# Mixing stage of the second graph layer: product accumulation split between Scalar, Vector and GpSimd, and group preparation moved one group earlier

A Trainium2 kernel in raw Bass, reviewed for correctness before it was run.

## The reference

~~~python
import numpy as np
import jax
import jax.numpy as jnp
def _softmax(x, axis=-1):
    return jax.nn.softmax(x, axis=axis)
def _gelu(x):
    return jax.nn.gelu(x, approximate=True)
def _silu(x):
    return jax.nn.silu(x)
def _sigmoid(x):
    return jax.nn.sigmoid(x)
def _layernorm(x, axis=-1, eps=1e-05):
    m = jnp.mean(x, axis=axis, keepdims=True)
    v = jnp.var(x, axis=axis, keepdims=True)
    return (x - m) / jnp.sqrt(v + eps)
def _scatter_add(tgt, idx, src, axis=0):
    return tgt.at[idx].add(src)
def _segment_sum(src, seg, n):
    return jax.ops.segment_sum(src, seg, n)
kernel_name = 'mk_adj_preln_d2_adj_r2_9c2e24'
def setup_inputs(seed: int=0):
    np.random.seed(seed)
    _w = jnp.asarray
    def _rec_inputs():
        import jax
        import jax.numpy as jnp
        _gk = jax.random.key(seed)
        x = -0.0005207 + 1.001 * jax.random.normal(jax.random.fold_in(_gk, 1), (4096, 128), jnp.float32)
        _w = (1.0 + jnp.arange(4096, dtype=jnp.float32)) ** (-0.5)
        _w = _w / _w.mean()
        _pij = jnp.clip(0.00390625 * _w[:, None] * _w[None, :], 0.0, 1.0)
        _a = jax.random.uniform(jax.random.fold_in(_gk, 2), (4096, 4096)) < _pij
        _a = jnp.logical_or(_a, jnp.eye(4096, dtype=bool))
        _af = _a.astype(jnp.float32)
        _af = _af * jax.random.uniform(jax.random.fold_in(_gk, 3), (4096, 4096), jnp.float32, 0.05, 1)
        adj = _af
        return (x, adj)
    x, adj = _rec_inputs()
    def _L0_gnn_setup():
        import jax, jax.numpy as jnp
        import numpy as np
        N = 4096
        D_IN = 128
        D_OUT = 128
        key = jax.random.key(seed)
        k1, k2, k3 = jax.random.split(key, 3)
        input = jax.random.normal(k1, (N, D_IN), dtype=jnp.float32)
        adjacencyMatrix = jax.random.uniform(k2, (N, N), dtype=jnp.float32)
        W = jax.random.normal(k3, (D_OUT, D_IN), dtype=jnp.float32) * (1.0 / np.sqrt(D_IN))
        return {'input': input, 'adjacencyMatrix': adjacencyMatrix, 'W': W}
    _L0_gnn_all = _L0_gnn_setup()
    _L0_gnn_in = {k: v for k, v in _L0_gnn_all.items() if k in ('W',)}
    del _L0_gnn_all
    def _L1_gnn_setup():
        import jax, jax.numpy as jnp
        import numpy as np
        N = 10000
        D = 128
        F = 128
        K = F // 8
        key = jax.random.key(seed)
        k1, k2, k3, k4, k5 = jax.random.split(key, 5)
        h = jax.random.normal(k1, (N, D), dtype=jnp.float32)
        adj = jax.random.uniform(k2, (N, N), dtype=jnp.float32)
        W1 = jax.random.normal(k3, (D, K), dtype=jnp.float32) * 0.05
        W2 = jax.random.normal(k4, (K, D, F), dtype=jnp.float32) * 0.05
        b = jax.random.normal(k5, (K, F), dtype=jnp.float32) * 0.05
        return {'h': h, 'adj': adj, 'W1': W1, 'W2': W2, 'b': b}
    _L1_gnn_all = _L1_gnn_setup()
    _L1_gnn_in = {k: v for k, v in _L1_gnn_all.items() if k in ('W1', 'W2', 'b')}
    del _L1_gnn_all
    return {'x': x, 'adj': adj, 'L0_gnn_W': _L0_gnn_in['W'], 'L1_gnn_W1': _L1_gnn_in['W1'], 'L1_gnn_W2': _L1_gnn_in['W2'], 'L1_gnn_b': _L1_gnn_in['b']}
def reference(x, adj, L0_gnn_W, L1_gnn_W1, L1_gnn_W2, L1_gnn_b):
    import jax
    import jax.numpy as jnp
    def _L0_gnn_ref(input, adjacencyMatrix, W):
        import jax, jax.numpy as jnp
        import numpy as np
        N = 4096
        D_IN = 128
        D_OUT = 128
        d_inv_sqrt = jnp.sum(adjacencyMatrix, axis=1) ** (-0.5)
        A_norm = adjacencyMatrix * d_inv_sqrt[:, None] * d_inv_sqrt[None, :]
        h = A_norm @ input
        return h @ W.T
    def _L1_gnn_ref(h, adj, W1, W2, b):
        import jax, jax.numpy as jnp
        import numpy as np
        N = 10000
        D = 128
        F = 128
        K = F // 8
        node = h @ W1
        hw = jnp.einsum('nc,kcf->nkf', h, W2)
        x = jnp.einsum('nk,nkf->nf', node, hw)
        x = adj @ x
        x = x + node @ b
        return jax.nn.relu(x)
    h = jnp.maximum(_layernorm(x, axis=-1), 0.0)
    x = x + _L0_gnn_ref(h, adj, L0_gnn_W)
    h = jnp.maximum(_layernorm(x, axis=-1), 0.0)
    x = x + _L1_gnn_ref(h, adj, L1_gnn_W1, L1_gnn_W2, L1_gnn_b)
    return x
_drawn_inputs = setup_inputs
def setup_inputs(seed=0):
    import zlib
    import numpy as np
    out = dict(_drawn_inputs(seed))
    spreads = {}
    factors = {}
    for name, (base, spread) in spreads.items():
        noise = np.random.default_rng([zlib.crc32(name.encode()), seed]).standard_normal(out[name].shape)
        drawn = base * np.exp(spread * noise) if base else spread * noise
        out[name] = jnp.asarray(drawn.astype(out[name].dtype))
    for name, factor in factors.items():
        out[name] = (out[name] * factor).astype(out[name].dtype)
    return out
~~~

## The kernel before

This version passed the check below.

~~~python
from contextlib import ExitStack
import concourse.bass as bass
from concourse import mybir
P = 128
ALU = mybir.AluOpType
ACT = mybir.ActivationFunctionType
F32 = mybir.dt.float32
F32R = mybir.dt.float32r
class Steps:
    def __init__(self, sem, base=0):
        self.sem, self.base, self.n = sem, base, 0
    def inc(self, instruction):
        instruction.then_inc(self.sem, 1)
        self.n += 1
    def wait(self, eng):
        eng.wait_ge(self.sem, self.base + self.n)
def two_graph_layers(nc, x_in, adj, adj_t, w_t, w1, w2, b, out):
    N, F = x_in.shape
    K = w1.shape[1]
    T = N // P
    CH = 512
    NC = N // CH
    G = CH // P
    R = 4
    KQ = CH // F
    Q = K // KQ
    UJ = 4
    NU = T // UJ
    EPS = 1e-5
    assert F == P and NC == 8 and NU == 8 and T % R == 0
    with ExitStack() as ctx:
        def sb(name, shape, dtype=F32):
            return ctx.enter_context(nc.sbuf_tensor(name, shape, dtype))
        def sem(name):
            return ctx.enter_context(nc.semaphore(name))
        def alloc(stack, name, shape, dtype=F32):
            return stack.enter_context(nc.sbuf_tensor(name, shape, dtype))
        xs = sb("xs", [P, N])
        prop_t = sb("prop_t", [P, N])
        node_t = prop_t[0:K, :]
        w2_raw = prop_t[:, 0:K * F]
        part_blk = sb("part_blk", [P, 2, P])
        feat = sb("feat", [P, 2, F])
        w_ts = sb("w_ts", [P, F])
        w1_raw = sb("w1_raw", [P, K])
        bs = sb("bs", [K, F])
        ident = sb("ident", [P, P])
        ones = sb("ones", [P, 2])
        eps = sb("eps", [P, 1])
        zero = sb("zero", [P, 1])
        stats = sb("stats", [P, T, 6])
        tmp = sb("tmp", [P, 5, T])
        ln = sb("ln", [P, T, 2])
        natsum = sb("natsum", [P, T])
        rows = sb("rows", [P, T])
        root = sb("root", [P, T])
        dnew = sb("dnew", [P, 2])
        deg = sb("deg", [P, T])
        coef = sb("coef", [P, 2, 2])
        ln2 = sb("ln2", [P, G, 2])
        node = sb("node", [P, 2, G * K])
        act2 = sb("act2", [P, 2, CH])
        with ExitStack() as early:
            w2_hi = alloc(early, "w2_hi", [P, K * F], F32R)
            w2_lo = alloc(early, "w2_lo", [P, K * F], F32R)
            w1_hi = alloc(early, "w1_hi", [P, P], F32R)
            w1_lo = alloc(early, "w1_lo", [P, P], F32R)
            prop_g = alloc(early, "prop_g", [P, CH])
            h2 = alloc(early, "h2", [P, CH])
            h2_hi = alloc(early, "h2_hi", [P, 2, CH], F32R)
            h2_lo = alloc(early, "h2_lo", [P, 2, CH], F32R)
            prods = alloc(early, "prods", [P, 2, 2 * KQ * F])
            accs = alloc(early, "accs", [P, 2, 2, F])
            sums = alloc(early, "sums", [P, 2, F])
        adj_hi = sb("adj_hi", [P, 2, UJ * CH], F32R)
        adj_lo = sb("adj_lo", [P, 2, UJ * CH], F32R)
        stage_2 = 2 * K * F + 2 * P + 6 * CH + 4 * KQ * F + 6 * F
        sb("rest_of_stage_2_buffers", [P, stage_2 - 4 * UJ * CH])
        with ExitStack() as early:
            pieces = alloc(early, "pieces", [P, (R + 2) * N])
            part = alloc(early, "part", [P, N])
        ring = [pieces[:, s * N:(s + 1) * N] for s in range(R)]
        nat = [pieces[:, (R + s) * N:(R + s + 1) * N] for s in range(2)]
        units = sb("units", [P, NU * UJ * CH])
        unit = [units[:, s * UJ * CH:(s + 1) * UJ * CH] for s in range(NU)]
        mixed_hi = sb("mixed_hi", [P, N], F32R)
        mixed_lo = sb("mixed_lo", [P, N], F32R)
        ps = [ctx.enter_context(nc.psum_tensor(f"ps{i}", [P, CH], F32)) for i in range(8)]
        tail, psrow = ps[7], ps[7][:, 0:1]
        ps_y, ps_t, ps_node, ps_node_t = ps[4], ps[5], ps[6], ps[7]
        def scalar_banks(t):
            return [0] if t % 2 == 0 else [0, 1]
        s_x = sem("x_landed")
        s_w = sem("weights_landed")
        s_nat = [sem(f"nat_landed{i}") for i in range(2)]
        s_ring = [sem(f"strip_landed{i}") for i in range(R)]
        s_unit = [sem(f"unit_landed{i}") for i in range(NU)]
        s_const = sem("constants_set")
        s_natsum = sem("natural_part_summed")
        s_part = sem("part_block_ready")
        s_strip_read = sem("strip_read_by_vector")
        s_tail = sem("tail_product_ready")
        s_tail_added = sem("tail_added")
        s_rowps = sem("rowsum_in_psum")
        s_rows = sem("rowsum_ready")
        s_root = sem("root_ready")
        s_coef = sem("coefficients_ready")
        s_feat = sem("features_ready")
        s_step = sem("step_multiplied")
        s_v = sem("vector_steps")
        s_var = sem("variance_ready")
        s_std = sem("std_ready")
        s_evac = sem("propagated_out_of_psum_by_scalar")
        s_evacv = sem("propagated_out_of_psum_by_vector")
        s_pg = sem("propagated_group_copied")
        s_y = sem("y_ready")
        s_x1 = sem("x1_ready")
        s_passed = sem("scalar_wait_passed")
        s_var2 = sem("variance2_ready")
        s_std2 = sem("std2_ready")
        s_ln2 = sem("ln2_ready")
        s_h2 = sem("h2_ready")
        s_tr = sem("h2_transposed")
        s_h2t = sem("h2t_copied")
        s_nodeps = sem("node_in_psum")
        s_node = sem("node_copied")
        s_node_t = sem("node_t_copied")
        s_prod = sem("mix_products_ready")
        s_bank = [sem(f"mix_bank_read{q}") for q in range(Q)]
        s_prods = sem("scalar_products_ready")
        s_accs = sem("vector_sums_ready")
        s_pool = sem("pool_steps")
        s_sum = sem("tile_mixed")
        s_mix_hi = sem("mixed_hi_ready")
        s_mixed = sem("mixed_ready")
        s_w_split = sem("weights_hi_ready")
        s_w_lo = sem("weights_lo_ready")
        s_h2t_lo = sem("h2t_lo_ready")
        s_hi = sem("unit_hi_ready")
        s_lo = sem("unit_lo_ready")
        s_pass = sem("pool_wait_passed")
        s_um = sem("unit_multiplied")
        s_relu = sem("chunk_activated")
        s_back = sem("chunk_transposed_back")
        s_res = sem("chunk_result_ready")
        s_out = sem("result_stored")
        block = ctx.enter_context(nc.Block())
        adj_u = adj_t.rearrange("(u j p) i -> u p j i", j=UJ, p=P)
        def tile(buf, t):
            return buf[:, t * P:(t + 1) * P]
        def at(buf, start, size):
            return buf[:, bass.ds(start, size)]
        @block.sync
        def _(sp):
            def load_rows(k):
                if k >= 2:
                    sp.wait_ge(s_natsum, k - 1)
                sp.dma_start(nat[k % 2][:, 0:N - k * P], adj[k * P:(k + 1) * P, k * P:N]).then_inc(s_nat[k % 2], 16)
            load_rows(0)
            sp.dma_start(xs[:, :].rearrange("p (t f) -> p t f", f=F),
                         x_in.rearrange("(t p) f -> p t f", p=P)).then_inc(s_x, 16)
            for k in range(T):
                if k >= R:
                    sp.wait_ge(s_step, k - R + 1)
                    sp.wait_ge(s_strip_read, k - R + 1)
                sp.dma_start(ring[k % R], adj_t[k * P:(k + 1) * P, :]).then_inc(s_ring[k % R], 16)
                if k + 1 < T:
                    load_rows(k + 1)
            def load_unit(c, u):
                sp.dma_start(unit[u].rearrange("p (j i) -> p j i", j=UJ),
                             adj_u[u][:, :, bass.ds(c * CH, CH)]).then_inc(s_unit[u], 16)
            sp.wait_ge(s_step, T)
            sp.wait_ge(s_strip_read, T)
            for u in range(NU):
                load_unit(0, u)
            with sp.Fori(1, NC) as c:
                for u in range(NU):
                    sp.wait_ge(s_lo, c * NU + (u + 1 - NU))
                    load_unit(c, u)
            sp.wait_ge(s_out, 16 * NC)
        @block.gpsimd
        def _(pool):
            nc.gpsimd.memset(eps[:, :], EPS).then_inc(s_const, 1)
            nc.gpsimd.memset(zero[:, :], 0.0).then_inc(s_const, 1)
            nc.gpsimd.memset(w1_hi[:, K:P].bitcast(F32), 0.0).then_inc(s_const, 1)
            nc.gpsimd.memset(w1_lo[:, K:P].bitcast(F32), 0.0).then_inc(s_const, 1)
            nc.gpsimd.memset(ones[:, :], 1.0).then_inc(s_const, 1)
            nc.gpsimd.memset(ident[:, :], 0.0).then_inc(s_const, 1)
            pool.wait_ge(s_const, 6)
            nc.gpsimd.affine_select(out=ident[:, :], in_=ident[:, :], compare_op=ALU.not_equal, fill=1.0, base=0,
                                    pattern=[[-1, P]], channel_multiplier=1).then_inc(s_const, 1)
            def merge(g, t, step):
                idx = g * G + t
                p, a = prods[:, t % 2, :], accs[:, t % 2, :, :]
                pool.wait_ge(s_accs, idx + 1)
                step.inc(nc.gpsimd.tensor_tensor(a[:, 0, :], a[:, 0, :], a[:, 1, :], ALU.add))
                pool.wait_ge(s_prods, idx + 1)
                n = len(scalar_banks(t)) * KQ
                while n > 1:
                    n //= 2
                    step.inc(nc.gpsimd.tensor_tensor(p[:, 0:n * F], p[:, 0:n * F], p[:, n * F:2 * n * F], ALU.add))
                    step.wait(pool)
                nc.gpsimd.tensor_tensor(sums[:, t % 2, :], a[:, 0, :], p[:, 0:F], ALU.add).then_inc(s_sum, 1)
                pool.wait_ge(s_mix_hi, idx + 1)
                pool.sem_inc(s_pass, 1)
                dst = bass.ds(g * CH + t * P, P)
                nc.gpsimd.tensor_tensor(mixed_lo[:, dst], sums[:, t % 2, :], mixed_hi[:, dst].bitcast(F32),
                                        ALU.subtract).then_inc(s_mixed, 1)
            with pool.Fori(0, NC) as g:
                per = sum(1 + (len(scalar_banks(t)) * KQ).bit_length() - 1 for t in range(G))
                step = Steps(s_pool, g * per)
                for t in range(G):
                    merge(g, t, step)
                assert step.n == per
        @block.scalar
        def _(act):
            act.dma_start(w_ts[:, :], w_t).then_inc(s_w, 16)
            act.dma_start(w1_raw[:, :], w1).then_inc(s_w, 16)
            act.dma_start(bs[:, :], b).then_inc(s_w, 16)
            act.dma_start(w2_raw.rearrange("c (k f) -> c k f", f=F), w2.rearrange("k c f -> c k f")).then_inc(s_w, 16)
            act.wait_ge(s_const, 7)
            def sum_rows(k):
                n = N - k * P
                act.wait_ge(s_nat[k % 2], 16 * (k // 2 + 1))
                nc.scalar.activation(nat[k % 2][:, 0:n], nat[k % 2][:, 0:n], ACT.Copy,
                                     accum_out=natsum[:, k:k + 1]).then_inc(s_natsum, 1)
            act.wait_ge(s_var, 1)
            nc.scalar.activation(tmp[:, 0, :], tmp[:, 4, :], ACT.Sqrt, bias=zero[:, 0:1]).then_inc(s_std, 1)
            sum_rows(0)
            for k in range(T):
                act.wait_ge(s_rows, k + 1)
                nc.scalar.activation(root[:, k:k + 1], rows[:, k:k + 1], ACT.Sqrt,
                                     bias=zero[:, 0:1]).then_inc(s_root, 1)
                act.wait_ge(s_coef, k + 1)
                if k >= 2:
                    act.wait_ge(s_step, k - 1)
                nc.scalar.activation(feat[:, k % 2, :], tile(xs, k), ACT.Relu, scale=coef[:, k % 2, 0:1],
                                     bias=coef[:, k % 2, 1:2]).then_inc(s_feat, 1)
                if k + 1 < T:
                    sum_rows(k + 1)
                if k == T // 2:
                    act.wait_ge(s_w, 64)
                    nc.scalar.activation(w2_hi[:, :], w2_raw, ACT.Copy).then_inc(s_w_split, 1)
                    nc.scalar.activation(w1_hi[:, 0:K], w1_raw[:, :], ACT.Copy).then_inc(s_w_split, 1)
            act.wait_ge(s_w_lo, 2)
            act.wait_ge(s_step, T)
            for c in range(0, NC - 1, 2):
                nc.scalar.activation(prop_t[:, c * CH:(c + 1) * CH], ps[c][:, :], ACT.Copy).then_inc(s_evac, 1)
            act.wait_ge(s_evac, 4)
            act.wait_ge(s_evacv, 3)
            act.wait_ge(s_tail_added, T)
            def pass_wait(semaphore, value):
                act.wait_ge(semaphore, value)
                act.sem_inc(s_passed, 1)
            def copy_group(g, first=False):
                if not first:
                    pass_wait(s_y, g)
                nc.scalar.activation(prop_g[:, :], at(prop_t, g * CH, CH), ACT.Copy).then_inc(s_pg, 1)
            def std(g):
                act.wait_ge(s_var2, g + 1)
                nc.scalar.activation(tmp[:, 0, 0:G], tmp[:, 4, 0:G], ACT.Sqrt, bias=zero[:, 0:1]).then_inc(s_std2, 1)
            def normed(g, first=False):
                if not first:
                    act.wait_ge(s_tr, g)
                pass_wait(s_ln2, g + 1)
                for t in range(G):
                    nc.scalar.activation(tile(h2, t), at(xs, g * CH + t * P, P), ACT.Relu, scale=ln2[:, t, 0:1],
                                         bias=ln2[:, t, 1:2]).then_inc(s_h2, 1)
            def high_part(g, par, slot_used=True):
                act.wait_ge(s_tr, g + 1)
                if slot_used:
                    act.wait_ge(s_prod, (g - 1) * (Q * G))
                nc.scalar.activation(h2_hi[:, par, :], ps_t[:, :], ACT.Copy).then_inc(s_h2t, 1)
            def copy_node_t(g):
                pass_wait(s_nodeps, g + 1)
                nc.scalar.activation(node_t[:, bass.ds(g * CH, CH)], ps_node_t[0:K, :], ACT.Copy).then_inc(s_node_t, 1)
            def products(g, par, t, first=False):
                if not first:
                    act.wait_ge(s_sum, g * G + (t - 1))
                act.wait_ge(s_node, g + 1)
                for q in scalar_banks(t):
                    act.wait_ge(s_prod, g * (Q * G) + (t * Q + q + 1))
                    for kk in range(KQ):
                        k = q * KQ + kk
                        ins = nc.scalar.activation(prods[:, t % 2, k * F:(k + 1) * F], ps[q][:, kk * F:(kk + 1) * F],
                                                   ACT.Copy, scale=node[:, par, t * K + k:t * K + k + 1])
                    ins.then_inc(s_bank[q], 1)
                act.wait_ge(s_bank[q], q_uses(g, t))
                act.sem_inc(s_prods, 1)
            def mix_high(g, t):
                pass_wait(s_sum, g * G + (t + 1))
                nc.scalar.activation(mixed_hi[:, bass.ds(g * CH + t * P, P)], sums[:, t % 2, :],
                                     ACT.Copy).then_inc(s_mix_hi, 1)
            def q_uses(g, t):
                return g * G + (t + 1)
            def group(g, par, first=False, last=False, slot_used=True):
                if not last:
                    copy_group(g + 1)
                products(g, par, 0, first)
                if not first:
                    mix_high(g - 1, G - 1)
                products(g, par, 1, first)
                mix_high(g, 0)
                if not last:
                    std(g + 1)
                products(g, par, 2)
                mix_high(g, 1)
                if not last:
                    normed(g + 1)
                    high_part(g + 1, 1 - par, slot_used)
                products(g, par, 3)
                mix_high(g, 2)
                if not last:
                    copy_node_t(g + 1)
            copy_group(0, first=True)
            std(0)
            normed(0, first=True)
            high_part(0, 0, slot_used=False)
            copy_node_t(0)
            group(0, 0, first=True, slot_used=False)
            group(1, 1)
            with act.Fori(1, NC // 2 - 1) as it:
                group(it * 2, 0)
                group(it * 2 + 1, 1)
            group(NC - 2, 0)
            group(NC - 1, 1, last=True)
            mix_high(NC - 1, G - 1)
            act.wait_ge(s_prod, Q * T)
            act.wait_ge(s_mixed, T)
            def activate(c, h):
                act.wait_ge(s_um, c * NU + NU)
                nc.scalar.activation(act2[:, h, :], ps[h][:, :], ACT.Relu).then_inc(s_relu, 1)
            def store(c):
                act.wait_ge(s_res, c + 1)
                act.dma_start(out.rearrange("(t p) f -> p t f", p=P)[:, bass.ds(c * G, G), :],
                              at(xs, c * CH, CH).rearrange("p (t f) -> p t f", f=F)).then_inc(s_out, 16)
            def chunk(c, h, first=False):
                for u in range(NU):
                    if not (first and u < 2):
                        act.wait_ge(s_um, c * NU + (u - 1))
                    act.wait_ge(s_unit[u], c * 16 + 16)
                    nc.scalar.activation(adj_hi[:, u % 2, :], unit[u], ACT.Copy).then_inc(s_hi, 1)
                    if u == 1 and not first:
                        activate(c - 1, 1 - h)
                    if u == 5 and not first:
                        store(c - 1)
            chunk(0, 0, first=True)
            chunk(1, 1)
            with act.Fori(1, NC // 2) as it:
                chunk(it * 2, 0)
                chunk(it * 2 + 1, 1)
            activate(NC - 1, 1)
            store(NC - 1)
        @block.vector
        def _(dve):
            v = Steps(s_v)
            def then(instruction, step):
                step.inc(instruction)
                step.wait(dve)
            def variance(st, n, step):
                total, gap, sq, var = tmp[:, 1, 0:n], tmp[:, 2, 0:n], tmp[:, 3, 0:n], tmp[:, 4, 0:n]
                step.inc(nc.vector.tensor_tensor(total, st[:, 0:n, 1], st[:, 0:n, 4], ALU.add))
                step.inc(nc.vector.tensor_tensor(gap, st[:, 0:n, 1], st[:, 0:n, 4], ALU.subtract))
                then(nc.vector.tensor_tensor(sq, st[:, 0:n, 2], st[:, 0:n, 5], ALU.add), step)
                then(nc.vector.tensor_scalar(sq, sq, 1.0 / F, EPS, ALU.mult, ALU.add), step)
                then(nc.vector.tensor_tensor(gap, gap, gap, ALU.mult), step)
                return nc.vector.scalar_tensor_tensor(out=var, in0=gap, scalar=0.25, in1=sq, op0=ALU.mult, op1=ALU.add)
            def inverse_root(square, rt, dst, s, step):
                then(nc.vector.reciprocal(dst, rt), step)
                then(nc.vector.tensor_tensor(s, dst, dst, ALU.mult), step)
                then(nc.vector.tensor_tensor(s, s, square, ALU.mult), step)
                then(nc.vector.tensor_scalar(s, s, -0.5, 1.5, ALU.mult, ALU.add), step)
                then(nc.vector.tensor_tensor(dst, dst, s, ALU.mult), step)
            def ln_scales(n, dst, step):
                rstd = tmp[:, 0, 0:n]
                inverse_root(tmp[:, 4, 0:n], tmp[:, 0, 0:n], tmp[:, 2, 0:n], tmp[:, 3, 0:n], step)
                rstd = tmp[:, 2, 0:n]
                step.inc(nc.vector.tensor_copy(dst[:, 0:n, 0], rstd))
                return nc.vector.scalar_tensor_tensor(out=dst[:, 0:n, 1], in0=tmp[:, 1, 0:n], scalar=-0.5, in1=rstd,
                                                      op0=ALU.mult, op1=ALU.mult)
            dve.wait_ge(s_x, 16)
            for t in range(T):
                v.inc(nc.vector.bn_stats(stats[:, t, :], tile(xs, t)))
            v.wait(dve)
            variance(stats, T, v).then_inc(s_var, 1)
            dve.wait_ge(s_std, 1)
            then(ln_scales(T, ln, v), v)
            def degree(k):
                dve.wait_ge(s_natsum, k + 1)
                if k == 0:
                    nc.vector.tensor_copy(rows[:, 0:1], natsum[:, 0:1]).then_inc(s_rows, 1)
                else:
                    dve.wait_ge(s_rowps, k)
                    nc.vector.tensor_tensor(rows[:, k:k + 1], psrow, natsum[:, k:k + 1], ALU.add).then_inc(s_rows, 1)
                dve.wait_ge(s_root, k + 1)
                inverse_root(rows[:, k:k + 1], root[:, k:k + 1], deg[:, k:k + 1], dnew[:, 0:1], v)
                if k >= 2:
                    dve.wait_ge(s_feat, k - 1)
                nc.vector.tensor_scalar(coef[:, k % 2, :], ln[:, k, :], deg[:, k:k + 1], None,
                                        ALU.mult).then_inc(s_coef, 1)
            degree(0)
            tail_sum = prop_t[:, N - CH:N]
            for k in range(T):
                strip = ring[k % R]
                dve.wait_ge(s_ring[k % R], 16 * (k // R + 1))
                if k + 1 < T:
                    if k == 0:
                        ins = nc.vector.tensor_copy(part_blk[:, 1, :], tile(strip, 1))
                    else:
                        v.wait(dve)
                        if k >= 2:
                            dve.wait_ge(s_rowps, k - 1)
                        ins = nc.vector.tensor_tensor(part_blk[:, (k + 1) % 2, :], tile(part, k + 1),
                                                      tile(strip, k + 1), ALU.add)
                    ins.then_inc(s_part, 1)
                if k + 2 < T:
                    rest = slice((k + 2) * P, N)
                    if k == 0:
                        v.inc(nc.vector.tensor_copy(part[:, rest], strip[:, rest]))
                    else:
                        v.inc(nc.vector.tensor_tensor(part[:, rest], part[:, rest], strip[:, rest], ALU.add))
                dve.wait_ge(s_tail, k + 1)
                if k == 0:
                    nc.vector.tensor_copy(tail_sum, tail[:, :]).then_inc(s_tail_added, 1)
                else:
                    dve.wait_ge(s_tail_added, k)
                    nc.vector.tensor_tensor(tail_sum, tail_sum, tail[:, :], ALU.add).then_inc(s_tail_added, 1)
                v.wait(dve)
                dve.wait_ge(s_part, min(k + 1, T - 1))
                dve.sem_inc(s_strip_read, 1)
                if k + 1 < T:
                    degree(k + 1)
                if k == T // 2 + 1:
                    dve.wait_ge(s_w_split, 2)
                    nc.vector.tensor_tensor(w2_lo[:, :], w2_raw, w2_hi[:, :].bitcast(F32),
                                            ALU.subtract).then_inc(s_w_lo, 1)
                    nc.vector.tensor_tensor(w1_lo[:, 0:K], w1_raw[:, :], w1_hi[:, 0:K].bitcast(F32),
                                            ALU.subtract).then_inc(s_w_lo, 1)
            dve.wait_ge(s_step, T)
            for c in range(1, NC - 1, 2):
                nc.vector.tensor_copy(prop_t[:, c * CH:(c + 1) * CH], ps[c][:, :]).then_inc(s_evacv, 1)
            def prep_x1(g, step):
                dve.wait_ge(s_y, g + 1)
                for t in range(G):
                    xt = at(xs, g * CH + t * P, P)
                    step.inc(nc.vector.scalar_tensor_tensor(out=xt, in0=tile(ps_y, t), scalar=at(deg, g * G + t, 1),
                                                            in1=xt, op0=ALU.mult, op1=ALU.add))
                step.wait(dve)
                dve.sem_inc(s_x1, 1)
                for t in range(G):
                    step.inc(nc.vector.bn_stats(stats[:, t, :], at(xs, g * CH + t * P, P)))
                step.wait(dve)
                variance(stats, G, step).then_inc(s_var2, 1)
            def prep_ln(g, step):
                dve.wait_ge(s_std2, g + 1)
                then(ln_scales(G, ln2, step), step)
                dve.sem_inc(s_ln2, 1)
            def prep_node(g, par):
                dve.wait_ge(s_h2t, g + 1)
                nc.vector.tensor_tensor(h2_lo[:, par, :], ps_t[:, :], h2_hi[:, par, :].bitcast(F32),
                                        ALU.subtract).then_inc(s_h2t_lo, 1)
            def copy_node(g, par):
                dve.wait_ge(s_nodeps, g + 1)
                nc.vector.tensor_copy(node[:, par, :], ps_node[:, 0:G * K]).then_inc(s_node, 1)
            def combine(g, par, t, step, first=False):
                idx = g * G + t
                if not first:
                    dve.wait_ge(s_sum, idx - 1)
                dve.wait_ge(s_node, g + 1)
                n = 0
                for q in range(Q):
                    if q in scalar_banks(t):
                        continue
                    dve.wait_ge(s_prod, g * (Q * G) + (t * Q + q + 1))
                    for kk in range(KQ):
                        k = q * KQ + kk
                        src = ps[q][:, kk * F:(kk + 1) * F]
                        nd = node[:, par, t * K + k:t * K + k + 1]
                        acc = accs[:, t % 2, n % 2, :]
                        if n < 2:
                            step.inc(nc.vector.tensor_scalar(acc, src, nd, None, ALU.mult))
                        else:
                            dve.wait_ge(step.sem, step.base + (step.n - 1))
                            step.inc(nc.vector.scalar_tensor_tensor(out=acc, in0=src, scalar=nd, in1=acc,
                                                                    op0=ALU.mult, op1=ALU.add))
                        n += 1
                    if q < Q - 1:
                        dve.wait_ge(step.sem, step.base + step.n)
                        dve.sem_inc(s_bank[q], 1)
                step.wait(dve)
                dve.sem_inc(s_bank[Q - 1], 1)
                dve.sem_inc(s_accs, 1)
            def group(g, par, step, first=False, last=False):
                combine(g, par, 0, step, first)
                if not last:
                    prep_x1(g + 1, step)
                combine(g, par, 1, step, first)
                if not last:
                    prep_ln(g + 1, step)
                combine(g, par, 2, step)
                if not last:
                    prep_node(g + 1, 1 - par)
                combine(g, par, 3, step)
                if not last:
                    copy_node(g + 1, 1 - par)
            prep_x1(0, v)
            prep_ln(0, v)
            prep_node(0, 0)
            copy_node(0, 0)
            group(0, 0, v, first=True)
            group(1, 1, v)
            per = 2 * (KQ * sum(Q - len(scalar_banks(t)) for t in range(G)) + PREP)
            base = v.n - per
            with dve.Fori(1, NC // 2 - 1) as it:
                step = Steps(s_v, it * per + base)
                group(it * 2, 0, step)
                group(it * 2 + 1, 1, step)
                assert step.n == per, (step.n, per)
            step = Steps(s_v, base + per * (NC // 2 - 1))
            group(NC - 2, 0, step)
            group(NC - 1, 1, step, last=True)
            dve.wait_ge(s_hi, 1)
            def add_back(c, h):
                dve.wait_ge(s_back, c + 1)
                nc.vector.tensor_tensor(at(xs, c * CH, CH), ps[2 + h][:, :], at(xs, c * CH, CH),
                                        ALU.add).then_inc(s_res, 1)
            def chunk(c, h, first=False):
                for u in range(NU):
                    dve.wait_ge(s_hi, c * NU + (u + 1))
                    nc.vector.tensor_tensor(adj_lo[:, u % 2, :], unit[u], adj_hi[:, u % 2, :].bitcast(F32),
                                            ALU.subtract).then_inc(s_lo, 1)
                    if u == 3 and not first:
                        add_back(c - 1, 1 - h)
            chunk(0, 0, first=True)
            chunk(1, 1)
            with dve.Fori(1, NC // 2) as it:
                chunk(it * 2, 0)
                chunk(it * 2 + 1, 1)
            add_back(NC - 1, 1)
        @block.tensor
        def _(pe):
            pe.wait_ge(s_const, 7)
            def step1(k, j, first=False, last=False):
                f = feat[:, j % 2, :]
                strip = ring[j]
                pe.wait_ge(s_feat, k + 1)
                nc.tensor.matmul(tail[:, :], f, strip[:, N - CH:N], start=True, stop=True).then_inc(s_tail, 1)
                for c in range(NC - 1):
                    if c == 3 and not last:
                        pe.wait_ge(s_part, k + 1)
                        pe.wait_ge(s_tail_added, k + 1)
                        nc.tensor.matmul(psrow, part_blk[:, (j + 1) % 2, :], ones[:, 0:1], start=True,
                                         stop=True).then_inc(s_rowps, 1)
                    ins = nc.tensor.matmul(ps[c][:, :], f, strip[:, c * CH:(c + 1) * CH], start=first, stop=last)
                ins.then_inc(s_step, 1)
            for k in range(R):
                pe.wait_ge(s_ring[k], 16)
                step1(k, k, first=(k == 0))
            with pe.Fori(1, T // R - 1) as it:
                for j in range(R):
                    pe.wait_ge(s_ring[j], it * 16 + 16)
                    step1(it * R + j, j)
            for j in range(R):
                pe.wait_ge(s_ring[j], 16 * (T // R))
                step1(T - R + j, j, last=(j == R - 1))
            pe.wait_ge(s_w, 64)
            def y_product(g, first=False):
                if not first:
                    pe.wait_ge(s_x1, g)
                pe.wait_ge(s_pg, g + 1)
                for t in range(G):
                    ins = nc.tensor.matmul(tile(ps_y, t), tile(prop_g, t), w_ts[:, :], start=True, stop=True)
                ins.then_inc(s_y, 1)
            def transposes(g):
                pe.wait_ge(s_h2, (g + 1) * G)
                for t in range(G):
                    ins = nc.tensor.transpose(tile(ps_t, t), tile(h2, t), ident[:, :])
                ins.then_inc(s_tr, 1)
            def three(dst, left, right, first=True, last=True):
                (lh, ll), (rh, rl) = left, right
                nc.tensor.matmul(dst, lh, rh, start=first, stop=False)
                nc.tensor.matmul(dst, lh, rl, start=False, stop=False)
                return nc.tensor.matmul(dst, ll, rh, start=False, stop=last)
            def nodes(g, par, first=False):
                if not first:
                    pe.wait_ge(s_node_t, g)
                pe.wait_ge(s_h2t_lo, g + 1)
                h = (h2_hi[:, par, :], h2_lo[:, par, :])
                for t in range(G):
                    three(ps_node[:, t * K:(t + 1) * K], [tile(x, t) for x in h], (w1_hi[:, 0:K], w1_lo[:, 0:K]))
                three(ps_node_t[:, :], (w1_hi[:, :], w1_lo[:, :]), h).then_inc(s_nodeps, 1)
            def mix_products(g, par, t, first=False):
                for q in range(Q):
                    if not (first and t == 0):
                        pe.wait_ge(s_bank[q], g * G + t)
                    cols = slice(q * CH, (q + 1) * CH)
                    three(ps[q][:, :], (tile(h2_hi[:, par, :], t), tile(h2_lo[:, par, :], t)),
                          (w2_hi[:, cols], w2_lo[:, cols])).then_inc(s_prod, 1)
            def group(g, par, first=False, last=False):
                if not last:
                    y_product(g + 1)
                mix_products(g, par, 0, first)
                mix_products(g, par, 1)
                mix_products(g, par, 2)
                if not last:
                    transposes(g + 1)
                mix_products(g, par, 3)
                if not last:
                    nodes(g + 1, 1 - par)
            y_product(0, first=True)
            transposes(0)
            nodes(0, 0, first=True)
            group(0, 0, first=True)
            group(1, 1)
            with pe.Fori(1, NC // 2 - 1) as it:
                group(it * 2, 0)
                group(it * 2 + 1, 1)
            group(NC - 2, 0)
            group(NC - 1, 1, last=True)
            pe.wait_ge(s_mixed, T)
            pe.wait_ge(s_node_t, NC)
            def back(c, h, bank_used=True):
                if bank_used:
                    pe.wait_ge(s_res, c - 1)
                pe.wait_ge(s_relu, c + 1)
                for t in range(G):
                    ins = nc.tensor.transpose(tile(ps[2 + h], t), tile(act2[:, h, :], t), ident[:, :])
                ins.then_inc(s_back, 1)
            def chunk(c, h, first=False, bank_used=True):
                nc.tensor.matmul(ps[h][:, :], bs[:, :], node_t[:, bass.ds(c * CH, CH)], start=True, stop=False)
                for u in range(NU):
                    mixed = [(tile(mixed_hi, u * UJ + j), tile(mixed_lo, u * UJ + j)) for j in range(UJ)]
                    pe.wait_ge(s_hi, c * NU + (u + 1))
                    for j in range(UJ):
                        for m in mixed[j]:
                            nc.tensor.matmul(ps[h][:, :], m, adj_hi[:, u % 2, j * CH:(j + 1) * CH],
                                             start=False, stop=False)
                    pe.wait_ge(s_lo, c * NU + (u + 1))
                    for j in range(UJ):
                        ins = nc.tensor.matmul(ps[h][:, :], mixed[j][0], adj_lo[:, u % 2, j * CH:(j + 1) * CH],
                                               start=False, stop=(u == NU - 1 and j == UJ - 1))
                    ins.then_inc(s_um, 1)
                    if u == 2 and not first:
                        back(c - 1, 1 - h, bank_used)
            chunk(0, 0, first=True)
            chunk(1, 1, bank_used=False)
            chunk(2, 0, bank_used=False)
            chunk(3, 1)
            with pe.Fori(2, NC // 2) as it:
                chunk(it * 2, 0)
                chunk(it * 2 + 1, 1)
            back(NC - 1, 1)
PREP = 4 + 4 + 5 + 5 + 2
def kernel(x, adj, L0_gnn_W, L1_gnn_W1, L1_gnn_W2, L1_gnn_b):
    import numpy as np
    import concourse.bacc as bacc
    from concourse.bass_utils import run_bass_kernel_spmd
    adj = np.asarray(adj)
    arrays = {
        "x": np.ascontiguousarray(x),
        "adj": np.ascontiguousarray(adj),
        "adj_t": np.ascontiguousarray(adj.T),
        "w_t": np.ascontiguousarray(np.asarray(L0_gnn_W).T),
        "w1": np.ascontiguousarray(L1_gnn_W1),
        "w2": np.ascontiguousarray(L1_gnn_W2),
        "b": np.ascontiguousarray(L1_gnn_b),
    }
    nc = bacc.Bacc("TRN2", target_bir_lowering=False, num_devices=1)
    args = [nc.dram_tensor(n, a.shape, mybir.dt.from_np(a.dtype), kind="ExternalInput").ap() for n, a in arrays.items()]
    out = nc.dram_tensor("out", arrays["x"].shape, F32, kind="ExternalOutput").ap()
    two_graph_layers(nc, *args, out)
    result = run_bass_kernel_spmd(nc, [arrays], core_ids=[0])
    return result.results[0]["out"]
~~~

## The change

The change shortens the tail of each mixed tile. Vector now seeds its four running sums from Scalar's bank 0 products, so GpSimd has only a short fold left, and GpSimd itself writes both the rounded high part and the remainder of the mixed tile. Preparation of a group (`y_product`, `prep_x1`, `std`, `prep_ln`, `normed`) runs two groups ahead of the mixing, and transposes and node products run one group ahead.

~~~diff
--- before.py
+++ after.py
@@ -69,13 +69,12 @@
             h2 = alloc(early, "h2", [P, CH])
             h2_hi = alloc(early, "h2_hi", [P, 2, CH], F32R)
             h2_lo = alloc(early, "h2_lo", [P, 2, CH], F32R)
             prods = alloc(early, "prods", [P, 2, 2 * KQ * F])
-            accs = alloc(early, "accs", [P, 2, 2, F])
-            sums = alloc(early, "sums", [P, 2, F])
+            accs = alloc(early, "accs", [P, 2, KQ * F])
         adj_hi = sb("adj_hi", [P, 2, UJ * CH], F32R)
         adj_lo = sb("adj_lo", [P, 2, UJ * CH], F32R)
-        stage_2 = 2 * K * F + 2 * P + 6 * CH + 4 * KQ * F + 6 * F
+        stage_2 = 2 * K * F + 2 * P + 6 * CH + 4 * KQ * F + 2 * KQ * F
         sb("rest_of_stage_2_buffers", [P, stage_2 - 4 * UJ * CH])
         with ExitStack() as early:
             pieces = alloc(early, "pieces", [P, (R + 2) * N])
             part = alloc(early, "part", [P, N])
@@ -129,10 +128,9 @@
         s_bank = [sem(f"mix_bank_read{q}") for q in range(Q)]
         s_prods = sem("scalar_products_ready")
         s_accs = sem("vector_sums_ready")
         s_pool = sem("pool_steps")
-        s_sum = sem("tile_mixed")
-        s_mix_hi = sem("mixed_hi_ready")
+        s_sum = sem("tile_sums_read")
         s_mixed = sem("mixed_ready")
         s_w_split = sem("weights_hi_ready")
         s_w_lo = sem("weights_lo_ready")
         s_h2t_lo = sem("h2t_lo_ready")
@@ -190,25 +188,27 @@
             nc.gpsimd.affine_select(out=ident[:, :], in_=ident[:, :], compare_op=ALU.not_equal, fill=1.0, base=0,
                                     pattern=[[-1, P]], channel_multiplier=1).then_inc(s_const, 1)
             def merge(g, t, step):
                 idx = g * G + t
-                p, a = prods[:, t % 2, :], accs[:, t % 2, :, :]
+                p, a = prods[:, t % 2, :], accs[:, t % 2, :]
                 pool.wait_ge(s_accs, idx + 1)
-                step.inc(nc.gpsimd.tensor_tensor(a[:, 0, :], a[:, 0, :], a[:, 1, :], ALU.add))
-                pool.wait_ge(s_prods, idx + 1)
-                n = len(scalar_banks(t)) * KQ
-                while n > 1:
-                    n //= 2
-                    step.inc(nc.gpsimd.tensor_tensor(p[:, 0:n * F], p[:, 0:n * F], p[:, n * F:2 * n * F], ALU.add))
+                if len(scalar_banks(t)) > 1:
+                    pool.wait_ge(s_prods, idx + 1)
+                    step.inc(nc.gpsimd.tensor_tensor(a, a, p[:, CH:2 * CH], ALU.add))
                     step.wait(pool)
-                nc.gpsimd.tensor_tensor(sums[:, t % 2, :], a[:, 0, :], p[:, 0:F], ALU.add).then_inc(s_sum, 1)
-                pool.wait_ge(s_mix_hi, idx + 1)
+                step.inc(nc.gpsimd.tensor_tensor(a[:, 0:2 * F], a[:, 0:2 * F], a[:, 2 * F:4 * F], ALU.add))
+                step.wait(pool)
+                step.inc(nc.gpsimd.tensor_tensor(a[:, 0:F], a[:, 0:F], a[:, F:2 * F], ALU.add))
+                pool.wait_ge(step.sem, step.base + step.n)
                 pool.sem_inc(s_pass, 1)
                 dst = bass.ds(g * CH + t * P, P)
-                nc.gpsimd.tensor_tensor(mixed_lo[:, dst], sums[:, t % 2, :], mixed_hi[:, dst].bitcast(F32),
+                step.inc(nc.gpsimd.tensor_copy(mixed_hi[:, dst], a[:, 0:F]))
+                pool.wait_ge(step.sem, step.base + step.n)
+                pool.sem_inc(s_pass, 1)
+                nc.gpsimd.tensor_tensor(mixed_lo[:, dst], a[:, 0:F], mixed_hi[:, dst].bitcast(F32),
                                         ALU.subtract).then_inc(s_mixed, 1)
             with pool.Fori(0, NC) as g:
-                per = sum(1 + (len(scalar_banks(t)) * KQ).bit_length() - 1 for t in range(G))
+                per = sum(2 + len(scalar_banks(t)) for t in range(G))
                 step = Steps(s_pool, g * per)
                 for t in range(G):
                     merge(g, t, step)
                 assert step.n == per
@@ -274,60 +274,52 @@
             def copy_node_t(g):
                 pass_wait(s_nodeps, g + 1)
                 nc.scalar.activation(node_t[:, bass.ds(g * CH, CH)], ps_node_t[0:K, :], ACT.Copy).then_inc(s_node_t, 1)
             def products(g, par, t, first=False):
+                idx = g * G + t
                 if not first:
-                    act.wait_ge(s_sum, g * G + (t - 1))
+                    act.wait_ge(s_mixed, idx - 1)
                 act.wait_ge(s_node, g + 1)
                 for q in scalar_banks(t):
                     act.wait_ge(s_prod, g * (Q * G) + (t * Q + q + 1))
                     for kk in range(KQ):
                         k = q * KQ + kk
                         ins = nc.scalar.activation(prods[:, t % 2, k * F:(k + 1) * F], ps[q][:, kk * F:(kk + 1) * F],
                                                    ACT.Copy, scale=node[:, par, t * K + k:t * K + k + 1])
                     ins.then_inc(s_bank[q], 1)
-                act.wait_ge(s_bank[q], q_uses(g, t))
+                act.wait_ge(s_bank[q], idx + 1)
                 act.sem_inc(s_prods, 1)
-            def mix_high(g, t):
-                pass_wait(s_sum, g * G + (t + 1))
-                nc.scalar.activation(mixed_hi[:, bass.ds(g * CH + t * P, P)], sums[:, t % 2, :],
-                                     ACT.Copy).then_inc(s_mix_hi, 1)
-            def q_uses(g, t):
-                return g * G + (t + 1)
-            def group(g, par, first=False, last=False, slot_used=True):
-                if not last:
-                    copy_group(g + 1)
+            def group(g, par, first=False, more=2, slot_used=True):
+                if more > 1:
+                    copy_group(g + 2)
                 products(g, par, 0, first)
-                if not first:
-                    mix_high(g - 1, G - 1)
+                if more > 0:
+                    high_part(g + 1, 1 - par, slot_used)
                 products(g, par, 1, first)
-                mix_high(g, 0)
-                if not last:
-                    std(g + 1)
                 products(g, par, 2)
-                mix_high(g, 1)
-                if not last:
-                    normed(g + 1)
-                    high_part(g + 1, 1 - par, slot_used)
+                if more > 1:
+                    std(g + 2)
+                if more > 0:
+                    copy_node_t(g + 1)
                 products(g, par, 3)
-                mix_high(g, 2)
-                if not last:
-                    copy_node_t(g + 1)
+                if more > 1:
+                    normed(g + 2)
             copy_group(0, first=True)
             std(0)
             normed(0, first=True)
+            copy_group(1)
             high_part(0, 0, slot_used=False)
+            std(1)
+            normed(1)
             copy_node_t(0)
             group(0, 0, first=True, slot_used=False)
             group(1, 1)
             with act.Fori(1, NC // 2 - 1) as it:
                 group(it * 2, 0)
                 group(it * 2 + 1, 1)
-            group(NC - 2, 0)
-            group(NC - 1, 1, last=True)
-            mix_high(NC - 1, G - 1)
+            group(NC - 2, 0, more=1)
+            group(NC - 1, 1, more=0)
             act.wait_ge(s_prod, Q * T)
-            act.wait_ge(s_mixed, T)
             def activate(c, h):
                 act.wait_ge(s_um, c * NU + NU)
                 nc.scalar.activation(act2[:, h, :], ps[h][:, :], ACT.Relu).then_inc(s_relu, 1)
             def store(c):
@@ -454,9 +446,9 @@
             def prep_ln(g, step):
                 dve.wait_ge(s_std2, g + 1)
                 then(ln_scales(G, ln2, step), step)
                 dve.sem_inc(s_ln2, 1)
-            def prep_node(g, par):
+            def prep_lo(g, par):
                 dve.wait_ge(s_h2t, g + 1)
                 nc.vector.tensor_tensor(h2_lo[:, par, :], ps_t[:, :], h2_hi[:, par, :].bitcast(F32),
                                         ALU.subtract).then_inc(s_h2t_lo, 1)
             def copy_node(g, par):
@@ -464,63 +456,64 @@
                 nc.vector.tensor_copy(node[:, par, :], ps_node[:, 0:G * K]).then_inc(s_node, 1)
             def combine(g, par, t, step, first=False):
                 idx = g * G + t
                 if not first:
-                    dve.wait_ge(s_sum, idx - 1)
+                    dve.wait_ge(s_mixed, idx - 1)
                 dve.wait_ge(s_node, g + 1)
-                n = 0
-                for q in range(Q):
-                    if q in scalar_banks(t):
-                        continue
+                dve.wait_ge(s_bank[0], idx + 1)
+                mine = [q for q in range(Q) if q not in scalar_banks(t)]
+                for q in mine:
                     dve.wait_ge(s_prod, g * (Q * G) + (t * Q + q + 1))
                     for kk in range(KQ):
                         k = q * KQ + kk
-                        src = ps[q][:, kk * F:(kk + 1) * F]
-                        nd = node[:, par, t * K + k:t * K + k + 1]
-                        acc = accs[:, t % 2, n % 2, :]
-                        if n < 2:
-                            step.inc(nc.vector.tensor_scalar(acc, src, nd, None, ALU.mult))
+                        acc = accs[:, t % 2, kk * F:(kk + 1) * F]
+                        before = acc
+                        if q == mine[0]:
+                            before = prods[:, t % 2, kk * F:(kk + 1) * F]
                         else:
-                            dve.wait_ge(step.sem, step.base + (step.n - 1))
-                            step.inc(nc.vector.scalar_tensor_tensor(out=acc, in0=src, scalar=nd, in1=acc,
-                                                                    op0=ALU.mult, op1=ALU.add))
-                        n += 1
+                            dve.wait_ge(step.sem, step.base + (step.n - KQ + 1))
+                        step.inc(nc.vector.scalar_tensor_tensor(out=acc, in0=ps[q][:, kk * F:(kk + 1) * F],
+                                                                scalar=node[:, par, t * K + k:t * K + k + 1],
+                                                                in1=before, op0=ALU.mult, op1=ALU.add))
                     if q < Q - 1:
                         dve.wait_ge(step.sem, step.base + step.n)
                         dve.sem_inc(s_bank[q], 1)
                 step.wait(dve)
                 dve.sem_inc(s_bank[Q - 1], 1)
                 dve.sem_inc(s_accs, 1)
-            def group(g, par, step, first=False, last=False):
+            def group(g, par, step, first=False, more=2):
                 combine(g, par, 0, step, first)
-                if not last:
-                    prep_x1(g + 1, step)
+                if more > 0:
+                    prep_lo(g + 1, 1 - par)
                 combine(g, par, 1, step, first)
-                if not last:
-                    prep_ln(g + 1, step)
+                if more > 1:
+                    prep_x1(g + 2, step)
                 combine(g, par, 2, step)
-                if not last:
-                    prep_node(g + 1, 1 - par)
+                if more > 0:
+                    copy_node(g + 1, 1 - par)
                 combine(g, par, 3, step)
-                if not last:
-                    copy_node(g + 1, 1 - par)
+                if more > 1:
+                    prep_ln(g + 2, step)
             prep_x1(0, v)
             prep_ln(0, v)
-            prep_node(0, 0)
+            prep_x1(1, v)
+            prep_lo(0, 0)
+            prep_ln(1, v)
             copy_node(0, 0)
             group(0, 0, v, first=True)
+            per = 2 * (KQ * sum(Q - len(scalar_banks(t)) for t in range(G)) + PREP)
             group(1, 1, v)
-            per = 2 * (KQ * sum(Q - len(scalar_banks(t)) for t in range(G)) + PREP)
             base = v.n - per
             with dve.Fori(1, NC // 2 - 1) as it:
                 step = Steps(s_v, it * per + base)
                 group(it * 2, 0, step)
                 group(it * 2 + 1, 1, step)
                 assert step.n == per, (step.n, per)
             step = Steps(s_v, base + per * (NC // 2 - 1))
-            group(NC - 2, 0, step)
-            group(NC - 1, 1, step, last=True)
-            dve.wait_ge(s_hi, 1)
+            group(NC - 2, 0, step, more=1)
+            group(NC - 1, 1, step, more=0)
+            dve.wait_ge(s_mixed, T)
+            dve.wait_ge(s_prod, Q * T)
             def add_back(c, h):
                 dve.wait_ge(s_back, c + 1)
                 nc.vector.tensor_tensor(at(xs, c * CH, CH), ps[2 + h][:, :], at(xs, c * CH, CH),
                                         ALU.add).then_inc(s_res, 1)
@@ -595,29 +588,30 @@
                         pe.wait_ge(s_bank[q], g * G + t)
                     cols = slice(q * CH, (q + 1) * CH)
                     three(ps[q][:, :], (tile(h2_hi[:, par, :], t), tile(h2_lo[:, par, :], t)),
                           (w2_hi[:, cols], w2_lo[:, cols])).then_inc(s_prod, 1)
-            def group(g, par, first=False, last=False):
-                if not last:
-                    y_product(g + 1)
+            def group(g, par, first=False, more=2):
                 mix_products(g, par, 0, first)
+                if more > 0:
+                    transposes(g + 1)
                 mix_products(g, par, 1)
+                if more > 1:
+                    y_product(g + 2)
                 mix_products(g, par, 2)
-                if not last:
-                    transposes(g + 1)
+                if more > 0:
+                    nodes(g + 1, 1 - par)
                 mix_products(g, par, 3)
-                if not last:
-                    nodes(g + 1, 1 - par)
             y_product(0, first=True)
+            y_product(1)
             transposes(0)
             nodes(0, 0, first=True)
             group(0, 0, first=True)
             group(1, 1)
             with pe.Fori(1, NC // 2 - 1) as it:
                 group(it * 2, 0)
                 group(it * 2 + 1, 1)
-            group(NC - 2, 0)
-            group(NC - 1, 1, last=True)
+            group(NC - 2, 0, more=1)
+            group(NC - 1, 1, more=0)
             pe.wait_ge(s_mixed, T)
             pe.wait_ge(s_node_t, NC)
             def back(c, h, bank_used=True):
                 if bank_used:
~~~

## The check

The check is the build for the chip, then a run in the instruction-level simulator with its race detector on. The run must end, and the outputs must be finite and agree with the reference within bounds. The ways it can end:

A. it passes
B. a data race: two accesses to the same memory (SBUF, PSUM or DRAM) that nothing orders, a PSUM bank conflict among them
C. a semaphore race: a wait that different increments can meet, or an increment or clear that is not ordered with a wait and can change what the wait sees
D. deadlock or hang: instructions wait on each other for ever, whether the build finds the cycle, the simulator stops, or the run times out
E. NaN or inf turns up in an output or on the way
F. wrong values: finite, but they differ from the reference by more than the check allows
G. a read of memory that was never written or still holds another tile's data, or an access out of bounds
H. the build refuses the kernel: no space, an operand or instruction that the hardware rules do not allow, or a check of the builder such as low-precision accumulation
I. the chip stops the program with an error

## The review, before the run

Constants: T=32, G=4, Q=4, KQ=4, CH=512, NC=8.

**prods, Scalar to Vector (new path).** Vector reads `prods[:, t % 2, kk*F...]` as `before`. It first passes `dve.wait_ge(s_bank[0], idx + 1)`, and only Scalar increments that semaphore, on its fourth bank 0 activation. For odd t the bank 1 half `p[:, CH:2 * CH]` goes to GpSimd after `s_prods >= idx+1`. For even t nobody reads that half. Reuse of a slot waits for `s_mixed >= idx-1`, meaning merge idx-2 is complete. That merge followed `s_accs`, hence Vector's reads.

**accs.** In later banks the wait is `step.n - KQ + 1`. At the second bank, kk=0, with n0 steps before the first bank, this is n0+4-4+1 = n0+1, exactly the writer of that quarter. Later kk values shift alike. GpSimd waits between its folds.

**Counts.**
- GpSimd: an even tile has 3 increments and an odd tile 4; `2 + len(scalar_banks(t))` gives 3 and 4, or 14 per group.
- Vector: 12+8+12+8 = 40 combine steps plus PREP 20 per group, so `per` is 120. Two static groups precede the loop and `base = v.n - per` fits it=1. After trips 1 and 2 the tail starts at `base + 3*per`.
- Preparation: groups 0 and 1 in the prologue, 2 and 3 in static groups 0 and 1, 4 to 7 in the loop. `more=1` and `more=0` end it correctly.

**Single buffers with the deeper lookahead.**
- `h2`: `normed(g+2)` waits `s_tr >= g+2`, so `transposes(g+1)` has read it.
- `prop_g`: `copy_group(g+2)` waits `s_y >= g+2`.
- `ln2` has no direct guard. `prep_ln(g+2)` follows `prep_lo(g+1)`, whose `s_h2t >= g+2` follows `s_tr`, which follows `s_h2` of `normed(g+1)`. In the prologue `prep_lo(0)` precedes `prep_ln(1)`.
- `tmp` and `stats`: each `prep_ln` finishes with a wait before the next `prep_x1`; `std` sits between them through `s_var2` and `s_std2`.
- `node_t` overlays `prop_t`, and chunk g+1 was copied out a group before `copy_node_t(g+1)`.

**Double buffers.** `h2_hi` is guarded by `s_prod >= (g-1)*16`, and `h2_lo` follows through `s_h2t`. `node[1-par]` is rewritten after `combine(g, 2)`. Its Scalar readers from group g-1 incremented `s_bank`, which TensorE awaited before the group g products.

**PSUM.** `ps_t` is rewritten after `nodes(g)` waited for `s_h2t_lo`. `ps_y` is guarded by `s_x1`, and `ps_node_t` by `s_node_t`. `ps_node` is safe because `combine(g, 0)` waits for `s_node` before `prep_lo(g+1)` raises `s_h2t_lo`.

**Deadlock.** In the prologue, `y_product(1)` needs `copy_group(1)`, which follows `normed(0)` and needs only group 0 work. In the body, `y_product(g+2)` needs `copy_group(g+2)` at the start of Scalar's group g and `prep_x1(g+1)` from the previous group. `copy_node_t(g+1)` before `products(g, 3)` needs `nodes(g+1)`, which TensorE issues before `mix_products(g, 3)`. No cycle was found.

**Stage change.** `adj_hi` overlays exactly `w2_hi` and `w2_lo`, so Scalar's `s_prod >= 128` is enough without `s_mixed`. `adj_lo` reaches 768 words into `prods` slot 0; Vector waits `s_mixed >= 32` and `s_prod >= 128`. TensorE reuses the mix banks after `s_mixed >= 32`, which covers Vector by `s_accs` and Scalar by `s_prods`. GpSimd's `mixed_hi` lies on old `nat[0]`; Vector awaited every `s_natsum` first.

**Space.** The stage-2 region is 10496 words and `stage_2` matches. The peak is about 49,990 words, roughly 200 KB per partition, under the 208 KiB that the Trainium skill's SBUF page calls usable.

**Numerics.** All 16 products enter each sum once; only the order changes. Least trust goes to `nc.gpsimd.tensor_copy(mixed_hi[:, dst], a[:, 0:F])`, where rounding to float32r moves from Scalar to GpSimd. GpSimd already wrote float32r into `mixed_lo`, and the subtraction reads back what was stored, after a wait.

A 88%, B 4%, C 1%, D 2%, E 0.5%, F 2%, G 0.5%, H 2%, I 0%

Forecast: A

## The result

The version passed the check.

## Why

The run ended, the race detector found nothing, and the values agreed with the reference. No run with a part left out is shown, so the reasons below come from the code, and every slip named is not run.

**Scalar's products as Vector's seed.** Vector now reads `prods[:, t % 2, kk * F:(kk + 1) * F]`, which Scalar writes. The order comes from `dve.wait_ge(s_bank[0], idx + 1)`. Bank 0 is in `scalar_banks(t)` for every t, so only Scalar raises `s_bank[0]`, on the last of its four activations for that bank. Without this wait, `s_prod` alone would order Vector behind TensorE but not behind Scalar, and the read of `prods` would race.

**Reuse of `prods` and `accs`.** Both engines wait for `s_mixed >= idx - 1` before writing a slot, so merge idx-2, the last user of that slot, has finished. A value of idx-2 would let tile idx overwrite sums that GpSimd was still folding.

**Running sums.** Each later bank adds to what the bank before it wrote. The wait at `step.n - KQ + 1` names exactly the writer of the same quarter. It is also redundant: every bank with `q < Q - 1` ends in `dve.wait_ge(step.sem, step.base + step.n)`, so the previous bank is already complete.

**Step counts.** Vector takes 12+8+12+8 = 40 combine steps plus 20 of `PREP` per group, so `per` is 120. GpSimd takes 3 steps on an even tile and 4 on an odd one, which is 14 per group. A `PREP` that disagreed with the loop body would stop the build at `assert step.n == per`.

**`mixed_hi` changes its writer.** It overlays `nat[0]`, which Scalar rewrites in place while summing rows. Scalar's wait for `s_sum` used to cover this. Now GpSimd waits for `s_accs`, Vector raises that only after its row loop, and that loop waited for every `s_natsum`.

**Lookahead with single buffers.** `h2`, `prop_g` and `ln2` were not doubled. `normed(g+2)` waits for `s_tr >= g+2`, and `copy_group(g+2)` waits for `s_y >= g+2`. `ln2` has no wait of its own, but at least two chains order it. `prep_ln(g+2)` follows `prep_lo(g+1)`, whose `s_h2t` follows `s_tr` and so all of `normed(g+1)`. `prep_ln(g+2)` also waits for `s_std2 >= g+3`, which `std(g+2)` raises, and Scalar runs that after `normed(g+1)`.

**Change of stage.** `adj_lo` covers words 4096 to 8192 of the region, and `prods` starts at 7424, so 768 words overlap. Vector now waits for `s_mixed` at T and `s_prod` at `Q * T` itself. Scalar could drop its `s_mixed` wait because `adj_hi` covers only `w2_hi` and `w2_lo`, which TensorE alone reads in the mixing stage.

**Values.** Even tiles sum bank 0 as seed and banks 1 to 3. Odd tiles sum bank 0 as seed and banks 2 and 3, and GpSimd adds bank 1 from `p[:, CH:2 * CH]`. Each of the 16 products enters once.

The evidence does not settle how much numerical margin remains, whether the version is faster, or which of the overlapping waits could go.

## On a chip

The split into `mixed_hi` and `mixed_lo` now depends on `nc.gpsimd.tensor_copy` rounding to float32r in the form TensorE consumes. If GpSimd left the value unrounded, `mixed_lo` would be zero and the low part could be lost in the matmul. No chip run is shown, and no skill page settles this conversion.

## The review in hindsight

The forecast was right. Two steps decided it: checking each shared buffer against the wait that frees it, and counting the steps, 40 + 20 per group on Vector and 14 on GpSimd, against `per`. The review also found the two least visible orderings. One is `ln2`, which has no wait of its own and which the review traced through `s_h2t` and `s_tr`. The other is `mixed_hi` on the old `nat[0]` after its writer moved from Scalar to GpSimd.

Two accounts are incomplete. For `ln2` the review leaves out `s_std2`, raised by `std(g+2)`, which Scalar runs after `normed(g+1)`. For `accs` the review says "the wait is `step.n - KQ + 1`" and rests the order on that arithmetic. The full wait at the end of each bank with `q < Q - 1` already completes the previous bank, so the order does not depend on it.

The place named as deserving the least trust, the GpSimd copy into float32r, caused no failure in the simulator. It remains the open point for a chip.

## What to carry to other kernels

When a buffer gets a new writer on another engine, check what its memory held before, since an ordering that came from the old writer's waits must now reach the new writer. When preparation moves further ahead, list the single buffers it writes and find for each the wait that proves the last reader is done, even if that wait stands in another function. When an engine's wait at a change of stage is dropped, compute which old buffers its new ones overlap and who still reads them.
